# A change to a kernel

A Trainium2 kernel in Tile. Each change is traced through the code before it is run; then its result is given, and at the end why.

## The inputs

From the reference program:

~~~python
kernel_name = 'mk_prb_d1_jaxref_r4_5d60d1'
~~~

The reference program's inputs, by name, type and shape:

~~~text
L0_attn_x: float32 [2, 4096, 512]
L0_attn_W_to_kv: float32 [128, 512]
L0_attn_W_compress: float32 [64, 128]
L0_attn_ln_gamma: float32 [64]
L0_attn_ln_beta: float32 [64]
L0_attn_W_q_comp: float32 [64, 64]
L0_attn_W_kv_comp: float32 [128, 64]
L0_attn_W_comp2lat: float32 [128, 64]
L0_attn_W_out_res: float32 [512, 128]
L0_attn_b_out_res: float32 [512]
L0_ffn_router_w: float32 [16, 512]
L0_ffn_gate_w: float32 [16, 512, 256]
L0_ffn_up_w: float32 [16, 512, 256]
L0_ffn_down_w: float32 [16, 256, 512]
L0_ffn_shared_gate_w: float32 [512, 512]
L0_ffn_shared_up_w: float32 [512, 512]
L0_ffn_shared_down_w: float32 [512, 512]
~~~

## The kernel

This version passes the check below.

~~~python
from contextlib import ExitStack
import concourse.bass as bass
import concourse.tile as tile
from concourse import mybir
from concourse.masks import make_identity
from concourse._compat import with_exitstack
F32 = mybir.dt.float32
I32 = mybir.dt.int32
U32 = mybir.dt.uint32
AF = mybir.ActivationFunctionType
ALU = mybir.AluOpType
AX = mybir.AxisListType
DRAM = bass.MemoryType.DRAM
PSUM = bass.MemoryType.PSUM
SP = mybir.EngineType.SP
ORDERED = {mybir.EngineType.PE, mybir.EngineType.DVE, mybir.EngineType.Activation}
P = 128
NB, T, D = 2, 4096, 512
NTOK = NB * T
NT = NTOK // P
NG = NTOK // 512
GPB = T // 512
NPR = T // 256
NPA = 7
DC = 64
NE, FE, FS = 16, 256, 512
TOPK = 2
EPS = 1e-5
NEG = -1e30
SCALE = 1.0 / 8.0
SB = 256
NPF = -(-(NTOK * TOPK - NE * (SB - 1)) // SB)
NBLK = (NTOK * TOPK + NE * (P - 1)) // P
NSG = NBLK - 2 * NPF
NU = NPF + NSG
NSLOT = NBLK * P
WBUFS = 3
GBUFS = 6
@with_exitstack
def tile_mla_then_moe(
    ctx: ExitStack,
    tc: tile.TileContext,
    x: bass.AP,
    W_to_kv: bass.AP,
    W_compress: bass.AP,
    ln_gamma: bass.AP,
    ln_beta: bass.AP,
    W_q_comp: bass.AP,
    W_kv_comp: bass.AP,
    W_comp2lat: bass.AP,
    W_out_res: bass.AP,
    b_out_res: bass.AP,
    router_w: bass.AP,
    gate_w: bass.AP,
    up_w: bass.AP,
    down_w: bass.AP,
    shared_gate_w: bass.AP,
    shared_up_w: bass.AP,
    shared_down_w: bass.AP,
    rope: bass.AP,
    out: bass.AP,
):
    nc = tc.nc
    mm, tr = nc.tensor.matmul, nc.tensor.transpose
    V, S, G = nc.vector, nc.scalar, nc.gpsimd
    dram = ctx.enter_context(tc.tile_pool(name="dram", bufs=1, space=DRAM))
    xn_d = dram.tile([NTOK, D + TOPK], F32, name="xn_d")
    acc_d = dram.tile([NTOK, D], F32, name="acc_d")
    y_d = dram.tile([NSLOT, D], F32, name="y_d")
    ps = ctx.enter_context(tc.tile_pool(name="ps", bufs=2, space=PSUM))
    def psA(name):
        return ps.tile([P, 2, 512], F32, tag="A", name=name)
    def psB(name):
        return ps.tile([P, 512], F32, tag="B", name=name)
    def psO(name, second=False):
        return ps.tile([P, 512], F32, tag="T" if second else "O", name=name, bufs=1)
    keep = ctx.enter_context(tc.tile_pool(name="keep", bufs=1))
    def kept(shape, dtype, name):
        return keep.tile(shape, dtype, tag=name, name=name)
    ident = kept([P, P], F32, "ident")
    make_identity(nc, ident)
    eps_t = kept([P, 1], F32, "eps_t")
    G.memset(eps_t, EPS)
    mask = kept([P, 512], F32, "mask")
    G.memset(mask, 0.0)
    G.affine_select(out=mask[:, 384:512], in_=mask[:, 384:512], compare_op=ALU.is_ge, fill=NEG,
                    base=0, pattern=[[-1, P]], channel_multiplier=1)
    qT = [kept([P, 512], F32, f"qT{h}") for h in range(GPB)]
    kT = [kept([P, 512], F32, f"kT{h}") for h in range(GPB)]
    vv = [kept([P, NB, 4, DC], F32, f"vv{h}") for h in range(GPB)]
    WO = kept([P, D], F32, "WO")
    rl = kept([P, NB, 2 * NPR], F32, "rl")
    pos_all = kept([P, TOPK, NT], U32, "pos_all")
    pos = [pos_all[:, k] for k in range(TOPK)]
    table = kept([P, NBLK], U32, "table")
    choice = kept([P, NBLK], F32, "choice")
    eb = kept([1, NU], I32, "eb")
    iot = kept([P, NBLK], F32, "iot")
    G.iota(iot, pattern=[[1, NBLK]], base=0, channel_multiplier=0, allow_small_or_imprecise_dtypes=True)
    at = ctx.enter_context(tc.tile_pool(name="at", bufs=2))
    tb = ctx.enter_context(tc.tile_pool(name="rt", bufs=1))
    ones = tb.tile([P, P], F32, name="ones")
    G.memset(ones, 1.0)
    tri = tb.tile([P, P], F32, name="tri")
    G.memset(tri, 1.0)
    G.affine_select(out=tri, in_=tri, compare_op=ALU.is_gt, fill=0.0, base=0,
                    pattern=[[1, P]], channel_multiplier=-1)
    oh = [tb.tile([P, NT, NE], F32, name=f"oh{k}") for k in range(TOPK)]
    ranks = tb.tile([P, TOPK, NT], F32, name="ranks")
    rank = [ranks[:, k] for k in range(TOPK)]
    run = tb.tile([P, NE], F32, name="run0")
    G.memset(run, 0.0)
    tok = tb.tile([P, TOPK, NT], F32, name="tok")
    pid = tb.tile([P, 1], F32, name="pid")
    G.iota(pid, pattern=[[1, 1]], base=0, channel_multiplier=1, allow_small_or_imprecise_dtypes=True)
    G.iota(tok, pattern=[[1, TOPK], [TOPK * P, NT]], base=0, channel_multiplier=TOPK, allow_small_or_imprecise_dtypes=True)
    ft2 = tb.tile([P, 1], F32, name="ft2")
    code = tb.tile([P, NE], F32, name="code")
    sums = [tb.tile([P, 2, NE], F32, name=f"sums{u}") for u in range(2)]
    codes = tb.tile([P, TOPK, NT], F32, name="codes")
    lo = tb.tile([P, TOPK, NT], F32, name="lo")
    hi = tb.tile([P, TOPK, NT], F32, name="hi")
    def offsets():
        cnt_i = tb.tile([P, NE], I32, name="cnt_i")
        V.tensor_copy(cnt_i, run)
        V.tensor_scalar(cnt_i, cnt_i, SB.bit_length() - 1, None, ALU.logical_shift_right)
        fr = tb.tile([P, 2, NE], F32, name="fr")
        V.tensor_copy(fr[:, 0, :], cnt_i)
        rem = tb.tile([P, NE], F32, name="rem")
        V.scalar_tensor_tensor(rem, fr[:, 0, :], -float(SB), run, ALU.mult, ALU.add)
        V.tensor_scalar(cnt_i, rem, float(P - 1), None, ALU.add)
        V.tensor_scalar(cnt_i, cnt_i, P.bit_length() - 1, None, ALU.logical_shift_right)
        V.tensor_copy(fr[:, 1, :], cnt_i)
        ca, cb = sums
        V.tensor_copy(ca, fr)
        s = 1
        while s < NE:
            V.tensor_copy(cb[:, :, 0:s], ca[:, :, 0:s])
            V.tensor_tensor(cb[:, :, s:], ca[:, :, s:], ca[:, :, 0:NE - s], ALU.add)
            ca, cb = cb, ca
            s *= 2
        V.tensor_scalar(ft2, ca[:, 0, NE - 1:NE], 2.0, None, ALU.mult)
        exc = tb.tile([P, 2, NE], F32, name="exc")
        V.tensor_tensor(exc, ca, fr, ALU.subtract)
        V.scalar_tensor_tensor(code, fr[:, 0, :], 128.0, exc[:, 0, :], ALU.mult, ALU.add)
        off = tb.tile([P, NE], F32, name="off")
        V.scalar_tensor_tensor(off, fr[:, 0, :], -2.0, exc[:, 1, :], ALU.mult, ALU.add)
        V.tensor_scalar(off, off, ft2, None, ALU.add)
        V.scalar_tensor_tensor(code, code, 256.0, off, ALU.mult, ALU.add)
        sums[:] = [ca, cb]
    def offsets_of_tokens():
        for k in range(TOPK):
            (V if k == 0 else G).tensor_tensor(oh[k], oh[k], code.unsqueeze(1).to_broadcast([P, NT, NE]), ALU.mult)
        for k in range(TOPK):
            V.tensor_reduce(codes[:, k, :], oh[k], AX.X, ALU.add)
    def slots():
        ci = tb.tile([P, TOPK, NT], U32, name="ci")
        V.tensor_copy(ci, codes)
        part = tb.tile([P, TOPK, NT], U32, name="part")
        field = []
        for shift, bits in ((15, 7), (8, 7), (0, 8)):
            V.tensor_scalar(part, ci, shift, (1 << bits) - 1, ALU.logical_shift_right, ALU.bitwise_and)
            f_k = tb.tile([P, TOPK, NT], F32, name=f"field{shift}")
            V.tensor_copy(f_k, part)
            field.append(f_k)
        fF, fA, fB = field
        V.scalar_tensor_tensor(fF, fF, float(SB), ranks, ALU.mult, ALU.is_le)
        V.scalar_tensor_tensor(fB, fA, -2.0, fB, ALU.mult, ALU.add)
        V.tensor_tensor(fB, fB, fF, ALU.mult)
        V.scalar_tensor_tensor(fA, fA, float(SB), ranks, ALU.mult, ALU.add)
        V.scalar_tensor_tensor(fA, fB, float(P), fA, ALU.mult, ALU.add)
        V.tensor_copy(pos_all, fA)
        V.tensor_scalar(part, pos_all, P - 1, None, ALU.bitwise_and)
        V.tensor_copy(lo, part)
        V.tensor_scalar(part, pos_all, 7, None, ALU.logical_shift_right)
        V.tensor_copy(hi, part)
    def experts_of_units():
        fb = tb.tile([P, 1], F32, name="fb")
        V.tensor_scalar(fb, pid, float(NPF), None, ALU.add)
        V.scalar_tensor_tensor(fb, pid, 2.0, fb, ALU.mult, ALU.min)
        ends = tb.tile([P, 2 * NE], F32, name="ends")
        V.tensor_scalar(ends[:, 0:NE], sums[0][:, 0, :], 2.0, None, ALU.mult)
        V.tensor_scalar(ends[:, NE:], sums[0][:, 1, :], ft2, None, ALU.add)
        V.tensor_scalar(ends, ends, fb, None, ALU.is_le)
        eu = tb.tile([P, 1], F32, name="eu")
        V.tensor_reduce(eu, ends, AX.X, ALU.add)
        over = tb.tile([P, 1], F32, name="over")
        V.tensor_tensor(over, fb, ft2, ALU.is_ge)
        V.scalar_tensor_tensor(eu, over, -float(NE), eu, ALU.mult, ALU.add)
        V.tensor_scalar(eu, eu, float(NE - 1), None, ALU.min)
        return eu
    def experts_to_row(eu):
        pt = psB("pt_eu")
        tr(pt[0:1, 0:P], eu, ident)
        V.tensor_copy(eb, pt[0:1, 0:NU])
    with tc.tile_pool(name="p1w", bufs=1) as pw:
        gam = pw.tile([P, 1], F32, name="gam")
        bet = pw.tile([P, 1], F32, name="bet")
        RC = pw.tile([P, 4, NE + DC], F32, name="RC")
        Wqk = pw.tile([P, P], F32, name="Wqk")
        Wqk_r = pw.tile([P, P], F32, name="Wqk_r")
        WvT = pw.tile([P, DC], F32, name="WvT")
        b_bc = pw.tile([P, D], F32, name="b_bc")
        Wg = pw.tile([P, 4, FS], F32, name="Wg")
        Wu = pw.tile([P, 4, FS], F32, name="Wu")
        Wd = pw.tile([P, 4, D], F32, name="Wd")
        with tc.tile_pool(name="pro", bufs=1) as pro:
            rw = pro.tile([NE, D], F32, name="rw")
            S.dma_start(out=rw, in_=router_w)
            wtk = pro.tile([P, D], F32, name="wtk")
            S.dma_start(out=wtk, in_=W_to_kv)
            wcm = pro.tile([DC, P], F32, name="wcm")
            S.dma_start(out=wcm, in_=W_compress)
            wqk = pro.tile([P, 2, DC], F32, name="wqk")
            wv = pro.tile([DC, 2, DC], F32, name="wv")
            wcl = pro.tile([P, 2, DC], F32, name="wcl")
            for u in range(2):
                S.dma_start(out=wqk[0:DC, u, :], in_=W_q_comp)
                S.dma_start(out=wqk[DC:P, u, :], in_=W_kv_comp[0:DC, :])
                S.dma_start(out=wv[:, u, :], in_=W_kv_comp[DC:P, :])
                S.dma_start(out=wcl[:, u, :], in_=W_comp2lat)
                S.dma_start(out=gam[u * DC:(u + 1) * DC, :], in_=ln_gamma.unsqueeze(1))
                S.dma_start(out=bet[u * DC:(u + 1) * DC, :], in_=ln_beta.unsqueeze(1))
            wor = pro.tile([P, 4, P], F32, name="wor")
            S.dma_start(out=wor, in_=W_out_res.rearrange("(c p) l -> p c l", p=P))
            G.dma_start(out=Wg, in_=shared_gate_w.rearrange("(c p) f -> p c f", p=P))
            G.dma_start(out=Wu, in_=shared_up_w.rearrange("(c p) f -> p c f", p=P))
            G.dma_start(out=Wd, in_=shared_down_w.rearrange("(c p) f -> p c f", p=P))
            S.dma_start(out=b_bc, in_=b_out_res.partition_broadcast(P))
            pt = psB("pt_rw")
            for c in range(4):
                tr(pt[:, c * NE:(c + 1) * NE], rw[:, c * P:(c + 1) * P], ident[:NE, :NE])
            V.tensor_copy(RC[:, :, 0:NE], pt[:, 0:4 * NE].rearrange("p (c e) -> p c e", e=NE))
            pt = psB("pt_wcm")
            tr(pt[:, 0:DC], wcm, ident[:DC, :DC])
            wcmT = pro.tile([P, DC], F32, name="wcmT")
            V.tensor_copy(wcmT, pt[:, 0:DC])
            pt = psB("pt_wc")
            for c in range(4):
                mm(out=pt[:, c * DC:(c + 1) * DC], lhsT=wtk[:, c * P:(c + 1) * P], rhs=wcmT,
                   start=True, stop=True)
            V.tensor_copy(RC[:, :, NE:], pt[:, 0:4 * DC].rearrange("p (c e) -> p c e", e=DC))
            pt = psB("pt_qk")
            tr(pt[:, 0:P], wqk.rearrange("p u d -> p (u d)"), ident)
            tr(pt[:, P:P + DC], wv.rearrange("p u d -> p (u d)"), ident[:DC, :DC])
            V.tensor_copy(Wqk, pt[:, 0:P])
            V.tensor_copy(WvT, pt[:, P:P + DC])
            for h in (0, DC):
                V.tensor_scalar(Wqk_r[:, h:h + 32], Wqk[:, h + 32:h + 64], -1.0, None, ALU.mult)
                V.tensor_copy(Wqk_r[:, h + 32:h + 64], Wqk[:, h:h + 32])
            pt = psB("pt_wor")
            for c in range(4):
                tr(pt[:, c * P:(c + 1) * P], wor[:, c, :], ident)
            wsum = pro.tile([P, D], F32, name="wsum")
            V.tensor_tensor(wsum, pt, wtk, ALU.add)
            pt = psB("pt_wo")
            mm(out=pt, lhsT=wcl.rearrange("p u d -> p (u d)"), rhs=wsum, start=True, stop=True)
            V.tensor_copy(WO, pt)
        with tc.tile_pool(name="p1", bufs=2) as p1:
            def load_x(g):
                t = p1.tile([P, 4, D], F32, tag="x", name=f"x{g}")
                nc.sync.dma_start(
                    out=t, in_=x[g * 512:(g + 1) * 512, :].rearrange("(i p) d -> p i d", p=P)
                )
                return t
            def rstd_of(mv, n, name):
                r = p1.tile([P, n], F32, tag="rstd", name=name, bufs=4)
                S.activation(r, mv[:, :, 1], AF.Sqrt, bias=eps_t)
                V.reciprocal(r, r)
                return r
            def front(g, xt):
                st = p1.tile([P, 4, 6], F32, tag="st", name=f"st{g}")
                mv = p1.tile([P, 4, 2], F32, tag="mv", name=f"mv{g}")
                for i in range(4):
                    V.bn_stats(st[:, i, :], xt[:, i, :])
                    V.bn_aggr(mv[:, i, :], st[:, i, :])
                r = rstd_of(mv, 4, f"rx{g}")
                xn = p1.tile([P, 4, D + TOPK], F32, tag="xn", name=f"xn{g}")
                for i in range(4):
                    V.tensor_scalar(xn[:, i, 0:D], xt[:, i, :], mv[:, i, 0:1], r[:, i:i + 1],
                                    ALU.subtract, ALU.mult)
                G.tensor_tensor(xt, xt, b_bc.unsqueeze(1).to_broadcast([P, 4, D]), ALU.add)
                return (xn,)
            def rank_of(g, idx8):
                nonlocal run
                j = slice(g * 4, g * 4 + 4)
                idf = p1.tile([P, 4, TOPK], F32, tag="idf", name=f"idf{g}")
                V.tensor_copy(idf, idx8[:, :, 0:TOPK])
                for k in range(TOPK):
                    V.tensor_tensor(oh[k][:, j, :], iot[:, 0:NE].unsqueeze(1).to_broadcast([P, 4, NE]),
                                    idf[:, :, k:k + 1].to_broadcast([P, 4, NE]), ALU.is_equal)
                both = p1.tile([P, 4, NE], F32, tag="both", name=f"both{g}")
                G.tensor_tensor(both, oh[0][:, j, :], oh[1][:, j, :], ALU.add)
                pt = psB(f"prk{g}")
                for u, W in enumerate((tri, ones)):
                    mm(out=pt[:, u * 64:(u + 1) * 64], lhsT=W, rhs=both.rearrange("p i e -> p (i e)"),
                       start=True, stop=True)
                sl = p1.tile([P, 4, NE], F32, tag="sl", name=f"sl{g}")
                for i in range(4):
                    V.tensor_tensor(sl[:, i, :], pt[:, i * NE:(i + 1) * NE], run, ALU.add)
                    nxt = tb.tile([P, NE], F32, tag="run", name=f"run{g}_{i}", bufs=3)
                    V.tensor_tensor(nxt, pt[:, 64 + i * NE:64 + (i + 1) * NE], run, ALU.add)
                    run = nxt
                for k in range(TOPK):
                    t = p1.tile([P, 4, NE], F32, tag="rkt", name=f"rkt{g}_{k}")
                    G.tensor_tensor(t, oh[k][:, j, :], sl, ALU.mult)
                    V.tensor_reduce(rank[k][:, j], t, AX.X, ALU.add)
            def group(g, xt, xn, cn, ahead):
                xnT = p1.tile([P, 4, 512], F32, tag="xnT", name=f"xnT{g}", bufs=1)
                for c in range(4):
                    pt = psB(f"pt{g}_{c}")
                    for i in range(4):
                        tr(pt[:, i * P:(i + 1) * P], xn[:, i, c * P:(c + 1) * P], ident)
                    (S.copy if c % 2 else V.tensor_copy)(xnT[:, c, :], pt)
                plc = psO(f"plc{g}")
                lc = plc.rearrange("p (i f) -> p i f", f=P)
                for i in range(4):
                    for c in range(4):
                        mm(out=lc[:, i, 0:NE + DC], lhsT=xnT[:, c, i * P:(i + 1) * P], rhs=RC[:, c, :],
                           start=(c == 0), stop=(c == 3))
                lg = p1.tile([P, 4, NE], F32, tag="lg", name=f"lg{g}")
                V.tensor_copy(lg, lc[:, :, 0:NE])
                st = p1.tile([P, 4, 6], F32, tag="st", name=f"stc{g}")
                mv = p1.tile([P, 4, 2], F32, tag="mv", name=f"mvc{g}")
                for i in range(4):
                    V.bn_stats(st[:, i, :], lc[:, i, NE:NE + DC])
                    V.bn_aggr(mv[:, i, :], st[:, i, :])
                r = rstd_of(mv, 4, f"rc{g}")
                b = g // GPB
                for i in range(4):
                    V.tensor_scalar(cn[:, i, b, :], lc[:, i, NE:NE + DC], mv[:, i, 0:1], r[:, i:i + 1],
                                    ALU.subtract, ALU.mult)
                top8 = p1.tile([P, 4, 8], F32, tag="top8", name=f"top8{g}")
                idx8 = p1.tile([P, 4, 8], U32, tag="idx8", name=f"idx8{g}")
                for i in range(4):
                    V.max(out=top8[:, i, :], in_=lg[:, i, :])
                    V.max_index(out=idx8[:, i, :], in_max=top8[:, i, :], in_values=lg[:, i, :])
                dl = p1.tile([P, 4, 1], F32, tag="dl", name=f"dl{g}")
                V.tensor_tensor(dl, top8[:, :, 1:2], top8[:, :, 0:1], ALU.subtract)
                S.activation(dl, dl, AF.Exp)
                ww = p1.tile([P, 4, 1], F32, tag="ww", name=f"ww{g}")
                V.tensor_scalar(ww, dl, 1.0, None, ALU.add)
                V.reciprocal(ww, ww)
                V.tensor_copy(xn[:, :, D:D + 1], ww)
                V.tensor_tensor(xn[:, :, D + 1:D + 2], dl, ww, ALU.mult)
                nxt = ahead()
                nc.sync.dma_start(
                    out=xn_d[g * 512:(g + 1) * 512, :].rearrange("(i p) d -> p i d", p=P), in_=xn
                )
                hT = p1.tile([P, 4, 512], F32, tag="hT", name=f"hT{g}", bufs=1)
                for f in range(4):
                    gu = psA(f"gu{g}_{f}")
                    for u, W in enumerate((Wg, Wu)):
                        for c in range(4):
                            mm(out=gu[:, u, :], lhsT=W[:, c, f * P:(f + 1) * P], rhs=xnT[:, c, :],
                               start=(c == 0), stop=(c == 3))
                    sg = p1.tile([P, 512], F32, tag="sg", name=f"sg{g}_{f}")
                    S.activation(sg, gu[:, 0, :], AF.Silu)
                    V.tensor_tensor(hT[:, f, :], sg, gu[:, 1, :], ALU.mult)
                rank_of(g, idx8)
                ac = p1.tile([P, 4, D], F32, tag="ac", name=f"ac{g}", bufs=1)
                for i in range(4):
                    pd = psO(f"pd{g}_{i}", second=(i % 2 == 0))
                    for f in range(4):
                        mm(out=pd, lhsT=hT[:, f, i * P:(i + 1) * P], rhs=Wd[:, f, :],
                           start=(f == 0), stop=(f == 3))
                    V.tensor_tensor(ac[:, i, :], pd, xt[:, i, :], ALU.add)
                nc.sync.dma_start(
                    out=acc_d[g * 512:(g + 1) * 512, :].rearrange("(i p) d -> p i d", p=P), in_=ac
                )
                if nxt is None:
                    offsets()
                    eu.append(experts_of_units())
                    offsets_of_tokens()
                    slots()
                return nxt
            eu = []
            def project(h, cn):
                cs = p1.tile([P, 2, 512], F32, tag="cs", name=f"cs{h}")
                nc.sync.dma_start(out=cs, in_=rope[:, :, h * 512:(h + 1) * 512])
                pt = psB(f"ptc{h}")
                for i in range(4):
                    tr(pt[:, i * P:(i + 1) * P], cn[:, i].rearrange("p b d -> p (b d)"), ident)
                chT = p1.tile([P, 512], F32, tag="chT", name=f"chT{h}")
                V.tensor_scalar(chT, pt, gam, bet, ALU.mult, ALU.add)
                for w, dst in ((0, qT[h]), (DC, kT[h])):
                    qk = psA(f"qk{h}_{w}")
                    for u, W in enumerate((Wqk, Wqk_r)):
                        for b in range(NB):
                            e = slice(b * DC, (b + 1) * DC)
                            mm(out=qk[e, u, :], lhsT=W[e, w:w + DC], rhs=chT[e, :], start=True, stop=True)
                    ro = p1.tile([P, 2, 512], F32, tag="ro", name=f"ro{h}_{w}")
                    V.tensor_tensor(ro, qk, cs, ALU.mult)
                    G.tensor_tensor(dst, ro[:, 0, :], ro[:, 1, :], ALU.add)
                pv = psA(f"pv{h}")
                for i in range(4):
                    for b in range(NB):
                        e = slice(b * DC, (b + 1) * DC)
                        mm(out=pv[:, b, i * DC:(i + 1) * DC], lhsT=chT[e, i * P:(i + 1) * P],
                           rhs=WvT[e, :], start=True, stop=True)
                S.copy(vv[h].rearrange("p b i d -> p b (i d)"), pv[:, :, 0:4 * DC])
            seq = [b * GPB + h for h in range(GPB) for b in range(NB)]
            x_first = load_x(seq[0])
            cur = (x_first, *front(seq[0], x_first))
            cn = None
            for n, g in enumerate(seq):
                def ahead(n=n):
                    if n + 1 == len(seq):
                        return None
                    t = load_x(seq[n + 1])
                    return (t, *front(seq[n + 1], t))
                if g < GPB:
                    cn = p1.tile([P, 4, NB, DC], F32, tag="cn", name=f"cn{g}")
                cur = group(g, *cur, cn, ahead)
                if g >= GPB:
                    project(g - GPB, cn)
            experts_to_row(eu.pop())
    waiting = []
    def exps(n, upto=None):
        while waiting and (n > 0 or (upto is not None and any(k <= upto for k, _ in waiting))):
            waiting.pop(0)[1]()
            n -= 1
    def bank_pair(name):
        t = psA(name)
        return t[:, 0, :], t[:, 1, :]
    def score_steps(E_tile, p, banks=bank_pair):
        rows = ([], [])
        steps = []
        for i in range(2):
            qb = 2 * p + i
            n = (qb + 1) * P
            nch = (n + 511) // 512
            mx = at.tile([P, NB, 8], F32, tag="mx", name=f"mx{qb}", bufs=4)
            sm = at.tile([P, NB, 4], F32, tag="sm", name=f"sm{qb}", bufs=4)
            nb = at.tile([P, NB], F32, tag="nb", name=f"nb{qb}", bufs=4)
            def chunk(c, i=i, qb=qb, n=n, nch=nch, mx=mx, sm=sm, nb=nb):
                w = min(512, n - c * 512)
                if c % 2 == 0:
                    rows[i].append(E_tile(p, f"E{qb}_{c}"))
                E = rows[i][c // 2]
                sc = banks(f"s{qb}_{c}")
                q = qT[p // 2][:, (qb % 4) * P:(qb % 4 + 1) * P]
                for b in range(NB):
                    e = slice(b * DC, (b + 1) * DC)
                    mm(out=sc[b][:, 0:w], lhsT=q[e, :], rhs=kT[c][e, 0:w], start=True, stop=True)
                o = (c % 2) * 512
                for b in range(NB):
                    dst, m = E[:, b, o:o + w], mx[:, b, c:c + 1]
                    if c == nch - 1:
                        V.tensor_tensor_reduce(out=dst, in0=sc[b][:, 0:w], in1=mask[:, 512 - w:], scale=SCALE,
                                               scalar=NEG, op0=ALU.add, op1=ALU.max, accum_out=m)
                    else:
                        V.tensor_scalar(dst, sc[b][:, 0:w], SCALE, None, ALU.mult, ALU.max, accum_out=m)
                if c < nch - 1:
                    return
                V.tensor_reduce(nb, mx[:, :, 0:nch], AX.X, ALU.max, negate=True)
                def piece(c, b, last):
                    w = min(1024, n - c * 1024)
                    E = rows[i][c][:, b, 0:w]
                    S.activation(E, E, AF.Exp, bias=nb[:, b:b + 1], accum_out=sm[:, b, c:c + 1])
                    if last:
                        r = rl[:, :, qb]
                        V.tensor_reduce(r, sm[:, :, 0:len(rows[i])], AX.X, ALU.add)
                        V.reciprocal(r, r)
                for c in range(len(rows[i])):
                    for b in range(NB):
                        last = c == len(rows[i]) - 1 and b == NB - 1
                        waiting.append(((p, c), lambda c=c, b=b, last=last: piece(c, b, last)))
            for c in range(nch):
                steps.append(lambda c=c, chunk=chunk: chunk(c))
        return rows, steps
    def attention(E_tile, first, last, rows, extras, alternate, E_read=lambda t: None):
        late = []
        def products(p, oT, eTs, n):
            for j, (eT, q0) in eTs:
                for b in range(NB):
                    mm(out=oT[b * DC:(b + 1) * DC, q0:256], lhsT=vv[j // 4][:, b, j % 4, :],
                       rhs=eT[:, b, q0:], start=(j == 0), stop=(j == n - 1))
            if eTs[-1][0] == n - 1:
                V.tensor_copy(qT[p // 2][:, (p % 2) * 256:(p % 2 + 1) * 256], oT[:, 0:256])
        for p in range(first, last):
            nxt, steps = score_steps(E_tile, p + 1) if p + 1 < last else (None, [])
            oT = psO(f"oT{p}", alternate and p % 2 == 1)
            more = extras(p)
            n, M = 2 * p + 2, p + 1
            early = max(1, M - 2)
            for m in range(M):
                exps(0, (p, (2 * m + 1) // 8))
                eTs = []
                for u in range(2):
                    j = 2 * m + u
                    i0 = 1 if j == n - 1 else 0
                    pt = psB(f"et{p}_{j}")
                    for b in range(NB):
                        for i in range(i0, 2):
                            tr(pt[:, b * 256 + i * P:b * 256 + (i + 1) * P],
                               rows[i][j // 8][:, b, (j % 8) * P:(j % 8 + 1) * P], ident)
                    if j % 8 == 7 or j == n - 1:
                        for i in range(2):
                            E_read(rows[i][j // 8])
                    eT = at.tile([P, NB, 256], F32, tag="eT", name=f"eT{p}_{j}", bufs=5)
                    (V.tensor_copy if u == 1 and alternate and m % 3 == 0 else S.copy)(
                        eT[:, :, i0 * P:], pt.rearrange("p (b q) -> p b q", b=NB)[:, :, i0 * P:])
                    eTs.append((j, (eT, i0 * P)))
                for f in more[len(more) * m // M:len(more) * (m + 1) // M]:
                    f()
                if m < early:
                    for f in steps[len(steps) * m // early:len(steps) * (m + 1) // early]:
                        f()
                exps(2)
                if late:
                    late.pop()()
                late.append(lambda p=p, oT=oT, eTs=eTs, n=n: products(p, oT, eTs, n))
            rows = nxt
        late.pop()()
    ring_k = ctx.enter_context(tc.tile_pool(name="rk", bufs=4))
    on_way = tc.tile_pool(name="wx", bufs=1)
    wx = on_way.__enter__()
    ring_a = tc.tile_pool(name="ra", bufs=4)
    ra_ = ring_a.__enter__()
    def E_of(pool, name):
        return pool.tile([P, NB, 1024], F32, tag="E", name=name)
    def E_first(p, name):
        return E_of(ring_k if p % 2 or p == 0 else ra_, name)
    assert NPA % 2 == 1
    in_order = tc.manual_schedule(engines=ORDERED)
    in_order.__enter__()
    rows, todo = score_steps(E_first, 0)
    for f in todo:
        f()
    exps(9)
    ptab = psO("ptab", second=True)
    def fill_table(n):
        j, k = n // TOPK * 4, n % TOPK
        ol = ra_.tile([P, 4, P], F32, tag="ol", name=f"ol{n}", bufs=3)
        V.tensor_tensor(ol, iot[:, 0:P].unsqueeze(1).to_broadcast([P, 4, P]),
                        lo[:, k, j:j + 4].unsqueeze(2).to_broadcast([P, 4, P]), ALU.is_equal)
        oht = ra_.tile([P, 4, NBLK], F32, tag="oht", name=f"oht{n}", bufs=3)
        V.tensor_tensor(oht, iot.unsqueeze(1).to_broadcast([P, 4, NBLK]),
                        hi[:, k, j:j + 4].unsqueeze(2).to_broadcast([P, 4, NBLK]), ALU.is_equal)
        G.tensor_tensor(oht, oht, tok[:, k, j:j + 4].unsqueeze(2).to_broadcast([P, 4, NBLK]), ALU.mult)
        tabled.append((ol, oht))
    tabled = []
    fills = NT // 4 * TOPK
    def add_table(n):
        ol, oht = tabled[n]
        for i in range(4):
            mm(out=ptab[:, 0:NBLK], lhsT=ol[:, i, :], rhs=oht[:, i, :], start=(n == 0 and i == 0),
               stop=(n == fills - 1 and i == 3))
    units = []
    for n in range(NPF):
        units.append((n, [2 * n, 2 * n + 1]))
        if n < NSG:
            units.append((NPF + n, [2 * NPF + n]))
    flow = [(u, blk) for u, blks in units for blk in blks]
    steps2 = [flow[n:n + 2] for n in range(0, len(flow), 2)]
    weights = {}
    gathered = {}
    def fetch(u):
        e = nc.values_load(
            eb[0:1, u:u + 1], engines=[SP], min_val=0, max_val=NE - 1,
            skip_runtime_bounds_check_because="a count of at most 16 flags, held to 15 on the chip",
        )
        k = len(weights) % (WBUFS + 1)
        pool, bufs = (wx, WBUFS) if k < WBUFS else (ex, 1)
        wgu = pool.tile([P, 4, 2 * FE], F32, tag="wgu", name=f"wgu{u}", bufs=bufs)
        wdn = pool.tile([P, 2, D], F32, tag="wdn", name=f"wdn{u}", bufs=bufs)
        nc.sync.dma_start(
            out=wgu[:, :, 0:FE],
            in_=gate_w[bass.ds(e, 1), :, :].rearrange("e (c p) f -> p (e c) f", p=P))
        nc.sync.dma_start(
            out=wgu[:, :, FE:],
            in_=up_w[bass.ds(e, 1), :, :].rearrange("e (c p) f -> p (e c) f", p=P))
        nc.sync.dma_start(
            out=wdn,
            in_=down_w[bass.ds(e, 1), :, :].rearrange("e (c p) f -> p (e c) f", p=P))
        weights[u] = wgu, wdn
    def fetch_for(t, upto=NU):
        todo = steps2[t] if upto == NU else units[:upto]
        for u, _ in todo:
            if u not in weights:
                fetch(u)
    def gather_for(t):
        for _, n in steps2[t] if t < len(steps2) else []:
            x_n = wx.tile([P, D + TOPK], F32, tag="xg", name=f"xg{n}", bufs=GBUFS)
            G.indirect_dma_start(
                out=x_n, out_offset=None, in_=xn_d,
                in_offset=bass.IndirectOffsetOnAxis(ap=table[:, n:n + 1], axis=0))
            gathered[n] = x_n
    def table_done():
        both = tb.tile([P, NBLK], U32, name="both")
        V.tensor_copy(both, ptab[:, 0:NBLK])
        V.tensor_scalar(table, both, 1, None, ALU.logical_shift_right)
        V.tensor_scalar(both, both, 1, None, ALU.bitwise_and)
        V.tensor_copy(choice, both)
    filling = [lambda: fill_table(0), lambda: fill_table(1), lambda: fetch_for(0, WBUFS)]
    for n in range(fills):
        if n + 2 < fills:
            filling.append(lambda n=n: fill_table(n + 2))
        filling.append(lambda n=n: add_table(n))
    filling += [table_done, lambda: [gather_for(t) for t in range(GBUFS // 2)]]
    macros = NPA * (NPA + 1) // 2 - NPA
    def fill(p):
        k = len(filling)
        done = p * (p + 1) // 2
        return filling[k * done // macros:k * (done + p + 1) // macros]
    attention(E_first, 0, NPA, rows, fill, False)
    ring_a.__exit__(None, None, None)
    with tc.tile_pool(name="ex", bufs=2) as ex:
        fetch_for(1)
        xts = {}
        acts = {}
        slot_w = {}
        def x_T(t):
            xt = ex.tile([P, 2, 4, P], F32, tag="xt", name=f"xt{t}")
            for v, (_, n) in enumerate(steps2[t]):
                x_n = gathered.pop(n)
                pt = psB(f"pxt{n}")
                for c in range(4):
                    tr(pt[:, c * P:(c + 1) * P], x_n[:, c * P:(c + 1) * P], ident)
                V.tensor_copy(xt[:, v].rearrange("p c t -> p (c t)"), pt)
                w = ex.tile([P, 1], F32, tag="sw", name=f"sw{n}", bufs=10)
                V.tensor_tensor(w, x_n[:, D + 1:D + 2], x_n[:, D:D + 1], ALU.subtract)
                V.scalar_tensor_tensor(w, w, choice[:, n:n + 1], x_n[:, D:D + 1], ALU.mult, ALU.add)
                slot_w[n] = w
            xts[t] = xt
        def gate_up(t):
            xt = xts.pop(t)
            pg = psA(f"pg{t}")
            h = ex.tile([P, 2, FE], F32, tag="h", name=f"eh{t}")
            for v, (u, n) in enumerate(steps2[t]):
                for c in range(4):
                    mm(out=pg[:, v, :], lhsT=xt[:, v, c, :], rhs=weights[u][0][:, c, :],
                       start=(c == 0), stop=(c == 3))
            for v, (_, n) in enumerate(steps2[t]):
                sg = ex.tile([P, FE], F32, tag="sg", name=f"esg{n}")
                S.activation(sg, pg[:, v, 0:FE], AF.Silu)
                V.tensor_tensor(h[:, v, :], sg, pg[:, v, FE:], ALU.mult)
            acts[t] = h
        def h_T(t):
            h = acts[t]
            w = len(steps2[t])
            pt = psO(f"pht{t}", second=(t % 2 == 1))
            for v in range(w):
                for c in range(2):
                    k = v * 2 + c
                    tr(pt[:, k * P:(k + 1) * P], h[:, v, c * P:(c + 1) * P], ident)
            hT = ex.tile([P, 4, P], F32, tag="ehT", name=f"ehT{t}")
            V.tensor_copy(hT[:, 0:2 * w].rearrange("p c t -> p (c t)"), pt[:, 0:w * FE])
            acts[t] = hT
        def down(t):
            hT = acts.pop(t)
            py = psA(f"py{t}")
            for v, (u, n) in enumerate(steps2[t]):
                for c in range(2):
                    mm(out=py[:, v, :], lhsT=hT[:, v * 2 + c, :], rhs=weights[u][1][:, c, :],
                       start=(c == 0), stop=(c == 1))
            for v, (_, n) in enumerate(steps2[t]):
                y = ex.tile([P, D], F32, tag="y", name=f"y{n}", bufs=4)
                S.activation(y, py[:, v, :], AF.Copy, scale=slot_w.pop(n))
                S.dma_start(out=y_d[n * P:(n + 1) * P, :], in_=y)
        rows, todo = score_steps(E_first, NPA, lambda name: [psB(f"{name}_{b}") for b in range(NB)])
        half = len(todo) // 2
        t0 = len(steps2) - 6 - len(todo)
        for t in range(2):
            x_T(t)
        for t in range(len(steps2) + 1):
            if t < len(steps2):
                fetch_for(min(t + 2, len(steps2) - 1))
                if t:
                    gather_for(t - 1 + GBUFS // 2)
                gate_up(t)
            if t0 <= t < t0 + len(todo):
                todo[t - t0]()
            if t:
                down(t - 1)
            if t >= t0 + half:
                exps(1)
            if t + 2 < len(steps2):
                x_T(t + 2)
            if t < len(steps2):
                h_T(t)
    on_way.__exit__(None, None, None)
    rb_ = ctx.enter_context(tc.tile_pool(name="rb", bufs=8))
    fin = ctx.enter_context(tc.tile_pool(name="fin", bufs=2))
    live = []
    def E_rest(p, name):
        pool = rb_ if sum(t[0] is rb_ for t in live) < 8 else ring_k
        t = E_of(pool, name)
        live.append((pool, t))
        return t
    def E_read(t):
        live[:] = [e for e in live if e[1] is not t]
    parts = {}
    def load_parts(p):
        if p >= NPR:
            return
        tiles = {}
        for i in range(2):
            for b in range(NB):
                j = b * (NT // NB) + 2 * p + i
                t = fin.tile([P, D], F32, tag="ac", name=f"fac{j}", bufs=12)
                nc.sync.dma_start(out=t, in_=acc_d[j * P:(j + 1) * P, :])
                tiles[i, b] = j, t
        for k in range(TOPK):
            for j, t in tiles.values():
                G.indirect_dma_start(
                    out=t, out_offset=None, in_=y_d,
                    in_offset=bass.IndirectOffsetOnAxis(ap=pos[k][:, j:j + 1], axis=0),
                    compute_op=ALU.add)
        parts[p] = tiles
    def combine(p, i):
        if i == 0:
            load_parts(p + 2)
        qb = 2 * p + i
        po = psA(f"po{qb}")
        for b in range(NB):
            e = slice(b * DC, (b + 1) * DC)
            mm(out=po[:, b, :], lhsT=qT[p // 2][e, (qb % 4) * P:(qb % 4 + 1) * P], rhs=WO[e, :],
               start=True, stop=True)
        for b in range(NB):
            j, a = parts[p][i, b]
            V.scalar_tensor_tensor(a, po[:, b, :], rl[:, b, qb:qb + 1], a, ALU.mult, ALU.add)
            nc.sync.dma_start(out=out[j * P:(j + 1) * P, :], in_=a)
    due = {}
    for c in range(NPR - 1):
        for i in range(2):
            due[6 + 7 * c + 3 * i] = (c, i)
    ends = {p: (p + 1) * (p + 2) // 2 - NPA * (NPA + 1) // 2 for p in range(NPA, NPR)}
    assert all(7 * c + 6 >= ends.get(c, 0) for c in range(NPR - 1)) and max(due) < ends[NPR - 1]
    def sums_of(p):
        first = ends[p] - (p + 1)
        return [lambda x=x: combine(*due[x]) if x in due else None for x in range(first, ends[p])]
    live += [(ring_k, t) for r in rows for t in r]
    for p in range(2):
        load_parts(p)
    attention(E_rest, NPA, NPR, rows, sums_of, True, E_read)
    for i in range(2):
        combine(NPR - 1, i)
    in_order.__exit__(None, None, None)
_INS = [
    'L0_attn_x', 'L0_attn_W_to_kv', 'L0_attn_W_compress', 'L0_attn_ln_gamma', 'L0_attn_ln_beta',
    'L0_attn_W_q_comp', 'L0_attn_W_kv_comp', 'L0_attn_W_comp2lat', 'L0_attn_W_out_res',
    'L0_attn_b_out_res', 'L0_ffn_router_w', 'L0_ffn_gate_w', 'L0_ffn_up_w', 'L0_ffn_down_w',
    'L0_ffn_shared_gate_w', 'L0_ffn_shared_up_w', 'L0_ffn_shared_down_w',
]
def _rope():
    import numpy as np
    inv = (np.float32(1.0) / np.float32(10000.0) ** (np.arange(0, DC, 2, dtype=np.float32) / np.float32(DC))).astype(np.float32)
    f = np.arange(T, dtype=np.float32)[None, :] * inv[:, None]
    c, s = np.cos(f), np.sin(f)
    return np.ascontiguousarray(np.stack([np.tile(c, (4, 1)), np.tile(s, (4, 1))], axis=1).astype(np.float32))
def kernel(**inputs):
    import numpy as np
    import concourse.bacc as bacc
    from concourse.bass_utils import run_bass_kernel_spmd as run
    nc = bacc.Bacc("TRN2", target_bir_lowering=False, num_devices=1)
    given = {name: np.ascontiguousarray(inputs[name]) for name in _INS}
    shape = given['L0_attn_x'].shape
    given['L0_attn_x'] = given['L0_attn_x'].reshape(NTOK, D)
    given['rope'] = _rope()
    arrays, args = {}, []
    for name, a in given.items():
        arrays[f"in_{name}_dram"] = a
        args.append(nc.dram_tensor(f"in_{name}_dram", a.shape, mybir.dt.from_np(a.dtype), kind="ExternalInput").ap())
    args.append(nc.dram_tensor("out_0_dram", (NTOK, D), F32, kind="ExternalOutput").ap())
    with tile.TileContext(nc) as tc:
        tile_mla_then_moe(tc, *args)
    r = run(nc, [arrays], core_ids=[0])
    return r.results[0]["out_0_dram"].reshape(shape)
~~~

## The check

Each version is built for the chip and then run in the instruction-level simulator with its race detector on. The run must end, and the outputs must be finite and agree with the reference within bounds. A version can fail by a data race, a semaphore race, a deadlock, NaN or inf, wrong values, a read of memory that it has not written, or a refusal by the build. The simulator fills memory that was never written with NaN and refuses most reads of bytes that still belong to an earlier tile. Tile gives a tile its slot at its first write; tiles of one tag take their slots in the order in which the code first writes them, while other ready work may be reordered; a deadlock over slots is found when the kernel is built. The race detector takes semaphore waits and drains, with what follows from them, as order. Queue order serves between TensorE's matmuls and transposes, except in the row-tile case below; on another engine it does not order a compute instruction's write after an earlier compute instruction's read, whatever the distance. It also counts as data races, when nothing orders them, two engines on one PSUM bank and 32-partition quadrant, reads included; two matmuls from different row tiles of one tiling mode into one bank and quadrant; and two Pool instructions in which different Q7 cores both read or both write the same 16 partitions, the cores being counted from each operand's start partition. A wait on an engine's compute instruction covers its earlier compute instructions. Most reads of SBUF or PSUM bytes last written under another tensor's name are refused, padding included.

## Change 1, to the kernel above

~~~diff
--- before.py
+++ after.py
@@ -469,48 +469,89 @@
             for c in range(nch):
                 steps.append(lambda c=c, chunk=chunk: chunk(c))
         return rows, steps
-    def attention(E_tile, first, last, rows, extras, alternate, E_read=lambda t: None):
+    H = P // 2
+    PLACES = {
+        1: (((0, 0),), ((0, 1),)),
+        2: (((0, 0), (1, 0)), ((0, 1), (1, 1))),
+        3: (((0, 0), (1, 0)), ((0, 1), (2, 1)), ((1, 1), (2, 0))),
+    }
+    def attention(E_tile, first, last, rows, extras, at_once, pool, E_read=lambda t: None):
         late = []
-        def products(p, oT, eTs, n):
-            for j, (eT, q0) in eTs:
+        def turn(p, js, n, copy):
+            places = PLACES[len(js)]
+            banks = [psB(f"et{p}_{js[0]}_{k}") if k < 2 else psO(f"et{p}_{js[0]}_{k}", True)
+                     for k in range(len(places))]
+            at_ = {uh: (k, x * 256) for k, pl in enumerate(places) for x, uh in enumerate(pl)}
+            eT = pool.tile([P, at_once, 2, NB, 2, H], F32, tag="eT", name=f"eT{p}_{js[0]}", bufs=2)
+            for u, j in enumerate(js):
                 for b in range(NB):
-                    mm(out=oT[b * DC:(b + 1) * DC, q0:256], lhsT=vv[j // 4][:, b, j % 4, :],
-                       rhs=eT[:, b, q0:], start=(j == 0), stop=(j == n - 1))
-            if eTs[-1][0] == n - 1:
-                V.tensor_copy(qT[p // 2][:, (p % 2) * 256:(p % 2 + 1) * 256], oT[:, 0:256])
+                    for i in range(1 if j == n - 1 else 0, 2):
+                        for h in range(2):
+                            k, o = at_[u, h]
+                            o += (b * 2 + i) * H
+                            e = slice(h * H, (h + 1) * H)
+                            tr(banks[k][:, o:o + H],
+                               rows[i][j // 8][e, b, (j % 8) * P:(j % 8 + 1) * P], ident[e, e])
+            for k, pl in enumerate(places):
+                whole = [x for x, (u, _) in enumerate(pl) if js[u] != n - 1]
+                if len(whole) == 2:
+                    (u0, h0), (u1, h1) = pl
+                    a, z = u0 * 2 + h0, u1 * 2 + h1
+                    dst = eT.rearrange("p u h b i q -> p (u h) (b i q)")[:, a:z + 1:z - a, :]
+                    copy(k, dst, banks[k].rearrange("p (x c) -> p x c", x=2))
+                    continue
+                for x, (u, h) in enumerate(pl):
+                    i0 = 0 if x in whole else 1
+                    src = banks[k][:, x * 256:(x + 1) * 256].rearrange("p (b i q) -> p b i q", b=NB, i=2)
+                    if i0:
+                        copy(k, eT[:, u, h, :, 1, :], src[:, :, 1, :])
+                    else:
+                        copy(k, eT[:, u, h].rearrange("p b i q -> p (b i q)"),
+                             banks[k][:, x * 256:(x + 1) * 256])
+            return eT
+        def products(p, oT, js, eT, n):
+            for u, j in enumerate(js):
+                i0 = 1 if j == n - 1 else 0
+                for b in range(NB):
+                    o = oT[b * DC:(b + 1) * DC, 0:256].rearrange("d (h i q) -> d h i q", h=2, i=2)
+                    e = eT[:, u, :, b]
+                    if i0:
+                        o, e = o[:, :, 1], e[:, :, 1]
+                    else:
+                        o, e = oT[b * DC:(b + 1) * DC, 0:256], e.rearrange("p h i q -> p h (i q)")
+                    mm(out=o, lhsT=vv[j // 4][:, b, j % 4, :], rhs=e, start=(j == 0), stop=(j == n - 1))
+            if js[-1] == n - 1:
+                V.tensor_copy(
+                    qT[p // 2][:, (p % 2) * 256:(p % 2 + 1) * 256].rearrange("d (i h q) -> d i h q", i=2, h=2),
+                    oT[:, 0:256].rearrange("d (h i q) -> d i h q", h=2, i=2))
         for p in range(first, last):
             nxt, steps = score_steps(E_tile, p + 1) if p + 1 < last else (None, [])
-            oT = psO(f"oT{p}", alternate and p % 2 == 1)
+            oT = psO(f"oT{p}")
             more = extras(p)
-            n, M = 2 * p + 2, p + 1
+            n = 2 * p + 2
+            M = -(-n // at_once)
+            cuts = [n * m // M for m in range(M + 1)]
             early = max(1, M - 2)
             for m in range(M):
-                exps(0, (p, (2 * m + 1) // 8))
-                eTs = []
-                for u in range(2):
-                    j = 2 * m + u
-                    i0 = 1 if j == n - 1 else 0
-                    pt = psB(f"et{p}_{j}")
-                    for b in range(NB):
-                        for i in range(i0, 2):
-                            tr(pt[:, b * 256 + i * P:b * 256 + (i + 1) * P],
-                               rows[i][j // 8][:, b, (j % 8) * P:(j % 8 + 1) * P], ident)
+                js = list(range(cuts[m], cuts[m + 1]))
+                exps(0, (p, js[-1] // 8))
+                def copy(k, dst, src, m=m):
+                    (V.tensor_copy if at_once == 3 and k == 1 and m % 2 == 0 else S.copy)(dst, src)
+                eT = turn(p, js, n, copy)
+                for j in js:
                     if j % 8 == 7 or j == n - 1:
                         for i in range(2):
                             E_read(rows[i][j // 8])
-                    eT = at.tile([P, NB, 256], F32, tag="eT", name=f"eT{p}_{j}", bufs=5)
-                    (V.tensor_copy if u == 1 and alternate and m % 3 == 0 else S.copy)(
-                        eT[:, :, i0 * P:], pt.rearrange("p (b q) -> p b q", b=NB)[:, :, i0 * P:])
-                    eTs.append((j, (eT, i0 * P)))
                 for f in more[len(more) * m // M:len(more) * (m + 1) // M]:
-                    f()
+                    if f:
+                        f()
                 if m < early:
                     for f in steps[len(steps) * m // early:len(steps) * (m + 1) // early]:
                         f()
-                exps(2)
+                exps(at_once)
                 if late:
                     late.pop()()
-                late.append(lambda p=p, oT=oT, eTs=eTs, n=n: products(p, oT, eTs, n))
+                late.append(lambda p=p, oT=oT, js=js, eT=eT, n=n: products(p, oT, js, eT, n))
             rows = nxt
         late.pop()()
     ring_k = ctx.enter_context(tc.tile_pool(name="rk", bufs=4))
@@ -604,7 +645,7 @@
         k = len(filling)
         done = p * (p + 1) // 2
         return filling[k * done // macros:k * (done + p + 1) // macros]
-    attention(E_first, 0, NPA, rows, fill, False)
+    attention(E_first, 0, NPA, rows, fill, 2, ra_)
     ring_a.__exit__(None, None, None)
     with tc.tile_pool(name="ex", bufs=2) as ex:
         fetch_for(1)
@@ -734,7 +775,7 @@
     live += [(ring_k, t) for r in rows for t in r]
     for p in range(2):
         load_parts(p)
-    attention(E_rest, NPA, NPR, rows, sums_of, True, E_read)
+    attention(E_rest, NPA, NPR, rows, sums_of, 3, fin, E_read)
     for i in range(2):
         combine(NPR - 1, i)
     in_order.__exit__(None, None, None)
~~~

### Trace

1. Hunks in order.
- Hunk 1a: adds `H = 64` and `PLACES`; `attention` takes `at_once`, `pool` in place of `alternate`.
- Hunk 1b: new `turn`: each transpose is split into halves h (input partitions 0-63, 64-127, `ident[e, e]`), written to two "B" tiles and, for three blocks, one "T" tile; one `eT` tile [P, at_once, 2, NB, 2, H], tag "eT", bufs=2, from `pool`.
- Hunk 1c: `products` uses column order (h i q) in `oT`; the final copy into `qT` is rearranged.
- Hunk 1d: `oT` always tag "O"; trips cut by `cuts`; `exps(at_once)`; `E_read` moves after `turn`.
- Hunk 2: first call with `at_once=2`, pool `ra_`.
- Hunk 3: second call with `at_once=3`, pool `fin`.

2. Row tiles, first call. n = 2p+2 is even, M = p+1, cuts = 0,2,4,…, so `js` always has two entries. `PLACES[2]` gives bank 0 = (0,0),(1,0) and bank 1 = (0,1),(1,1). The h=0 transposes, with operands on partitions 0-63, all write bank 0; the h=1 transposes, operands on 64-127, all write bank 1. Each bank sees one row tile only.

3. Row tiles, second call. p=7: n=16, M=6, cuts = 0,2,5,8,10,13,16; trips of two and three blocks. p=8: n=18, M=6, all threes. p=15: n=32, M=11, cuts = 0,2,5,…,29,32. `PLACES[3]`: bank 0 = (0,0),(1,0); bank 1 = (0,1),(2,1); bank 2 = (1,1),(2,0). Does bank 2 mix halves? It holds (u=1,h=1) at columns 0-255 and (u=2,h=0) at columns 256-511.

4. The first such trip is p=7, m=1, js=[2,3,4]. Order on TensorE: u=1 (j=3), b=0,1, i=0,1, h=0,1; the last instruction of u=1 is b=1,i=1,h=1: `at_[1,1]` = (2, 0), o = 0+3·64 = 192, output `banks[2][:, 192:256]`, input `rows[1][0][64:128, 1, 384:512]`, `ident[64:128, 64:128]`. The next instruction is u=2,b=0,i=0,h=0: `at_[2,0]` = (2, 256), output `banks[2][:, 256:320]`, input `rows[0][0][0:64, 0, 512:640]`, `ident[0:64, 0:64]`. Both outputs cover all 128 partitions of the one "T" bank, so all four quadrants. Both contract over 64 partitions, the same tiling mode, from row positions 64 and 0.

5. What orders the pair? The Trainium skill, "TensorE: Matmul & The Clock Gate", states that a transpose is a matmul and that the row position follows the operands' start partition. The Trainium skill, "PSUM — Partial Sum Buffer", states that different row tiles may not use one bank at once and that software must synchronise them; disjoint columns still collide. The check counts this pair as a data race and says queue order does not serve across row tiles. The two transposes write disjoint columns and read different tiles, so no data dependency joins them. The copies of the banks come after the whole `for u, j` loop, so no other engine's instruction stands between them. The exps for these rows were issued by `exps(0, (p, js[-1] // 8))` or earlier, and `rows[0][0]` was already read by u=0 and u=1, so the second transpose needs no fresh wait, and such a wait would cover ScalarE work, not the first transpose. `manual_schedule` gives queue order only. Tile, for two TensorE instructions on one bank, gives queue order as well. The pair is unordered, in every three-block trip of the second call.

6. Slot reuse across row tiles. `psB` with bufs=2 is taken twice per `turn`; a new tile in a "B" slot waits for the release of the old one, which follows its copy on ScalarE or VectorE, which waited on the transposes. That chain is semaphores, so a slot may change row tile safely.

7. Space. In `ra_`, `eT` is 2·2·2·2·64·4 = 4096 bytes, twice: 8 KiB. In `fin`, 3·512·4 = 6144 bytes, twice: 12 KiB. `at` loses 5 × 2 KiB = 10 KiB throughout. Net −2 KiB in the first call, +2 KiB in the second; small growth, not summed. PSUM tags remain A 4 banks, B 2, O 1, T 1.

8. Slots and deadlock. `eT` of trip m+1 is written before `products` of trip m is issued, so two are live; trip m+2's copies come after products m in code order, so bufs=2 suffices. `oT{p+1}` is first written by its first `products`, deferred to trip m=1 or the next pop, after the last products of p and the `qT` copy, popped in trip 0 of p+1; the single "O" slot frees on a VectorE copy issued earlier. "T" is `ptab` in the first call, where k<2 keeps `turn` off it; in the second call "T" is released by the bank-2 copy of the previous three-block trip. No cycle forms.

9. Copies and unwritten bytes. For bank 1 of three: a=1, z=5, slice 1:6:4 gives rows 1 and 5; bank 2: a=3, z=4; bank 0: a=0, z=2, step 2. All match `pl`. For j = n−1, i=0 is not transposed; the copy takes `src[:, :, 1, :]` only and `products` takes `e[:, :, 1]` only. In a two-block trip of the second call, u=2 of `eT` is neither written nor read. Each bank goes to one engine, since `copy` chooses by k. No read of unwritten bytes.

10. Values. `eT[:, u, :, b]` is (h, i, q), merged to (h, (i q)): 256 columns in (h i q) order, matching `oT`. j=0 is never n−1, since n≥2, so `start` covers columns 0-255 of each 64-partition half; the last matmul adds on columns 64-127 and 192-255, both written. The final copy maps (h i q) to (i h q), and i·128+h·64+q is the query index that `combine` reads. The strided output has runs of 64 fp32. Values agree.

11. `extras`. `fill(p)` and `sums_of(p)` still return per-p lists and the slice `len(more)*m//M` covers them whole for any M; `macros` = 21 and `ends` do not depend on the new M. With p=7, `first`=0..7 holds due 6 = combine(0,0), whose data come from the first call. Combine(c) for c≥7 falls at x ≥ 7c+6 ≥ ends[c]; c=14: due 104, ends[14] = 92, inside p=15's list; 104−92=12 of 16, trip m≥1, after the `qT` copy popped in trip 0. For c=7: due 55, far past ends[7]=8. Order holds. `exps(0, (p, js[-1]//8))` flushes every piece needed before `turn`.

12. Weighing. Space, slots, unwritten bytes and values close on the printed lines. The one fault is bank 2 of `PLACES[3]`, `((1, 1), (2, 0))`, which puts an h=1 and an h=0 transpose back to back in the "T" bank from different row tiles, first at p=7, js=[2,3,4], on every schedule. A refusal for space or for the strided operands is possible but not shown by the code. The forecast is a data race on that PSUM bank.

Verdict before the run: it fails with a data race (chance of passing: 17 in 100).

### Result

The version failed with a data race.

~~~text
PsumBankConflict: PSUM bank conflict (core 0): PE WRITE(et7_2_2_10457) and the earlier PE WRITE(et7_2_2_10457) both use PSUM bank 7, partitions 0-31, and nothing orders them: the earlier instruction is PE instruction #3981 and engine PE is only synchronized with PE instructions through #3961. PSUM collision: two Tensor Engine matmuls from different row tiles (stationary operands at SBUF partitions 64 and 0, tiling mode 64x128) write the same PSUM bank quadrant (partitions 0-127 and 0-127) without ordering. The PE array runs different row tiles of one tiling mode concurrently; on trn2 this is NRT error 1004 (PSUM_COLLISION) at 4 or more fp32 columns per matmul and silently wrong sums at 1-2 columns.
Prior Instruction I-10474 :  PE Matmult out=[dt.float32@et7_2_2_10457_set+192:[[512, 128], [1, 64]]] in=[dt.float32@ident_66_set+8256:[[128, 64], [1, 64]], dt.float32@E15_0_9733_set+132480:[[2048, 64], [1, 128]]] start_tensor_calc=True stop_tensor_calc=True is_transpose=True tile_size=(64, 128) tile_position=(64, 0) 
Current Instruction I-10475 :  PE Matmult out=[dt.float32@et7_2_2_10457_set+256:[[512, 128], [1, 64]]] in=[dt.float32@ident_66_set:[[128, 64], [1, 64]], dt.float32@E14_0_9414_set+512:[[2048, 64], [1, 128]]] start_tensor_calc=True stop_tensor_calc=True is_transpose=True tile_size=(64, 128) tile_position=(0, 0) 
~~~

## Trying a fix

Steps 4 and 5 already found this: bank 2 of `PLACES[3]` holds `(1, 1)` and `(2, 0)`, so in `et7_2_2` I-10474 (row position 64, columns from 192) and I-10475 (row position 0, columns from 256) share bank 7 unordered. A repair must put a semaphore chain between them; the copy of the first half, moved between them, supplies it.

~~~diff
--- before.py
+++ after.py
@@ -493,7 +493,9 @@
                             tr(banks[k][:, o:o + H],
                                rows[i][j // 8][e, b, (j % 8) * P:(j % 8 + 1) * P], ident[e, e])
+                if len(places) == 3 and u == 1:
+                    copy(2, eT[:, 1, 1].rearrange("p b i q -> p (b i q)"), banks[2][:, 0:256])
             for k, pl in enumerate(places):
                 whole = [x for x, (u, _) in enumerate(pl) if js[u] != n - 1]
-                if len(whole) == 2:
+                if len(whole) == 2 and k < 2:
                     (u0, h0), (u1, h1) = pl
                     a, z = u0 * 2 + h0, u1 * 2 + h1
@@ -502,4 +504,6 @@
                     continue
                 for x, (u, h) in enumerate(pl):
+                    if k == 2 and x == 0:
+                        continue
                     i0 = 0 if x in whole else 1
                     src = banks[k][:, x * 256:(x + 1) * 256].rearrange("p (b i q) -> p b i q", b=NB, i=2)
~~~

Tile serializes two engines on one bank of a tile, so the `(1, 1)` transposes precede the ScalarE copy, and the `(2, 0)` transposes wait for that copy. Block u=1 of three is never `n - 1`, so all 256 columns are written. Space and tile counts stay. The early copy moves the first write of `eT` forward, yet its slot needs only products issued a trip earlier. The remaining risk is a later fault that the race hid; a pass is likely. Chance of passing: 85 in 100.

The patched version passed the check.

The run confirms that the ScalarE copy between the two halves of bank 2 orders them, and the values agree; the patched version was not run on a chip. The patch cures the fault and keeps trips of three blocks. It gives up one merged copy for two, except where the third block is `n - 1`, which already took two, and TensorE's later transposes stand behind the first copy. A semaphore chain is not the only repair, as the try's "must" says: a separate bank for each row position would do as well. With three banks of two places each and three halves of each kind, though, one bank has to mix the two. Banks 0 and 1 hold one half each, so no further place needs mending.

## Why change 1 failed

The Trainium skill, "PSUM — Partial Sum Buffer", gives the rule, as the message does: different row tiles may not write one bank and quadrant unsynchronised. Before the change each transpose in `attention` took all 128 input partitions with the whole `ident`, so a bank had one row position.

A chip would be harmed: that page reports error 1004 at four or more fp32 columns, and these write 64 (not run on a chip).

The trace in hindsight. Steps 3 to 5 decided it: columns 192 and 256, row positions 64 and 0 and the trip js=[2,3,4] match the message.

Step 5, "read different tiles", is false: both read `ident`, at partitions 64 and 0; only the E tiles differ, and no order follows. Step 8, "released by the bank-2 copy of the previous three-block trip", fails for the first such trip, whose previous "T" holder is an odd `pht{t}`.

Step 5's queue-order claim for `manual_schedule` rested on unprinted builder behaviour; the message confirms it. The first result settles the doubts on space, strided operands and slot deadlock at build. The values of the failing version were not reached; those of the patched version agree with the reference. The trace named no second fault, and none showed.

To carry over. When matmuls or transposes are split by operand start partition, list for each PSUM bank and quadrant the operand start partitions of all its TensorE writers. A bank and quadrant written from two row positions of one tiling mode needs a wait or an explicit drain between them, or a separate bank or quadrant per position, even for disjoint columns.
